# A change to a kernel

A Trainium2 kernel in raw Bass. Each change is traced through the code before it is run; then its result is given, and at the end why.

## The inputs

From the reference program:

~~~python
kernel_name = 'mk_xattn_ffn_d1_seqx_r4_51f25f'
~~~

The reference program's inputs, by name, type and shape:

~~~text
x: float32 [4, 512, 512]
itok_BxS_13_99985: int32 [4, 512]
ctx_2048: float32 [4, 512, 512]
L0_ffn_router_w: float32 [8, 512]
L0_ffn_wg: float32 [8, 512, 512]
L0_ffn_wu: float32 [8, 512, 512]
L0_ffn_wd: float32 [8, 512, 512]
~~~

## The kernel

This version passes the check below. Parts that the changes do not touch are left out, as marked.

~~~python
from contextlib import ExitStack
import concourse.bass as bass
from concourse import mybir
ALU = mybir.AluOpType
ACT = mybir.ActivationFunctionType
X = mybir.AxisListType.X
F32 = mybir.dt.float32
F32R = mybir.dt.float32r
BF16 = mybir.dt.bfloat16
F16 = mybir.dt.float16
I16 = mybir.dt.int16
I32 = mybir.dt.int32
U32 = mybir.dt.uint32
P = 128
N = 2048
D = 512
K = D // P
TILES = N // P
E1, E2 = 4, 8
B1 = TILES + E1 - 1
B2 = TILES + E2 - 1
MATS = 3 * E2
ID_STEP = 25000 // E1
EPS = 1e-5
QMAX = 127.0
MAGIC = 12582912.0
ROW = D + 4
SCALE_COL, OFFSET_COL, STEP_COL, CUBE_COL = range(D, D + 4)
LATE = 2
MADE = 10
DVE_COLS = 1024
RING = 4
WARM_UP1, WARM_UP2 = 20, 9
class At:
    def __init__(self, first, stride=0, turn=None):
        self.first, self.stride, self.turn = first, stride, turn
    def __add__(self, n):
        return At(self.first + n, self.stride, self.turn)
    def __sub__(self, n):
        return self + -n
    def __mul__(self, n):
        return At(self.first * n, self.stride * n, self.turn)
    def __floordiv__(self, n):
        assert self.stride % n == 0
        return At(self.first // n, self.stride // n, self.turn)
    def __mod__(self, n):
        assert self.stride % n == 0
        return self.first % n
    def __ge__(self, n):
        return self.first >= n
    @property
    def v(self):
        return self.first if self.turn is None else self.turn * self.stride + self.first
    def within(self, low, high, turns=1):
        if self.turn is not None:
            assert low <= self.first, (low, self.first)
            return True
        return low <= self.first < high
def run_ticks(eng, first, last, loop_first, unroll, turns, tick):
    for t in range(first, loop_first):
        tick(At(t))
    with eng.Fori(0, turns) as turn:
        for u in range(unroll):
            tick(At(loop_first + u, unroll, turn))
    for t in range(loop_first + unroll * turns, last + 1):
        tick(At(t))
T1_FIRST, T1_LAST, T1_LOOP, T1_UNROLL, T1_TURNS = -2, B1 + 2, 5, 4, 3
T2_FIRST, T2_LAST, T2_LOOP, T2_UNROLL, T2_TURNS = -2, B2 + 3, 4, 4, 4
assert T1_LOOP + T1_UNROLL * T1_TURNS + 1 <= B1
assert T2_LOOP + T2_UNROLL * T2_TURNS + 2 <= B2
def moe_program(nc, x_in, tokens_in, ctx_in, router_in, weights_in, out):
    with ExitStack() as whole:
        stack = [whole]
        def sb(name, shape, dt):
            return stack[-1].enter_context(nc.sbuf_tensor(name, shape, dt))
        def sem(name):
            return whole.enter_context(nc.semaphore(name))
        x1_rows = nc.dram_tensor("x1_rows", [N, ROW], F32).ap()
        bank = [whole.enter_context(nc.psum_tensor(f"bank{i}", [P, D], F32)) for i in range(8)]
        ternary = sb("ternary", [P, MATS * K * D], BF16)
        ident = sb("ident", [P, P], F32)
        before = sb("before", [P, P], F32)
        ones = sb("ones", [P, P], F32)
        iota_i = sb("iota_i", [P, P], I32)
        iota = sb("iota", [P, P], F32)
        iota16 = sb("iota16", [P, P], F16)
        half_powers = sb("half_powers", [P, 2], F32)
        token1 = sb("token1", [P, TILES], F32)
        token1_i = sb("token1_i", [P, TILES], I32)
        token_ids = sb("token_ids", [P, TILES], I32)
        at_least = sb("at_least", [P, (E1 + 1) * TILES], F32)
        member1 = sb("member1", [P, E1 * TILES], F32)
        member2 = sb("member2", [P, E2 * B1], F32)
        scan = sb("scan", [P, E2 * B2], F32)
        earlier = sb("earlier", [P, E2 * B1], F32)
        placed = sb("placed", [P, E2 * B2], F32)
        place = sb("place", [P, B1], F32)
        place_block = sb("place_block", [P, B1], F32)
        place_row = sb("place_row", [P, B1], F32)
        small = sb("small", [P, 10, E2], F32)
        table1 = sb("table1", [P, B1], F32)
        valid1 = sb("valid1", [P, B1], F32)
        choice = sb("choice", [P, B1], F32)
        pad = sb("pad", [P, B2], F32)
        gather1 = sb("gather1", [P, B1], I32)
        store1 = sb("store1", [P, B1], I32)
        gather2 = sb("gather2", [P, B2], I32)
        store2 = sb("store2", [P, B2], I32)
# ... lines 109 to 126 left out
        def sort_vector(dve, link, member, n_exp, n_tiles, n_blocks, tokens, experts, gather, store, hots, lap,
                        meanwhile, before_rows):
            width = n_exp * n_tiles
            m = member[:, 0:width]
            m3 = m.rearrange("p (e t) -> p e t", e=n_exp)
            blocks, blocks_sum, excess, excess_sum, start, lift, part = (small[:, i, 0:n_exp] for i in range(7))
            count_ps = bank[7][:, 256:256 + n_exp]
            dve.tensor_reduce(part, m3, X, ALU.add)
            link(dve.tensor_tensor_scan(scan[:, 0:width], ones_wide[:, 0:width], m, 0.0, ALU.mult, ALU.add))
            link(dve.tensor_tensor(earlier[:, 0:width], scan[:, 0:width], m, ALU.subtract))
            dve.sem_inc(sorting, 1)
            meanwhile()
            dve.wait_ge(sort_pe, 2 * lap + 1)
            link(dve.tensor_scalar(blocks, count_ps, 1.0 / P, 0.5 - 0.5 / P, ALU.mult, ALU.add))
            link(dve.tensor_scalar(blocks, blocks, MAGIC, MAGIC, ALU.add, ALU.subtract))
            link(dve.scalar_tensor_tensor(excess, blocks, float(P), count_ps, ALU.mult, ALU.subtract))
            dve.tensor_tensor_scan(blocks_sum, ones[:, 0:n_exp], blocks, 0.0, ALU.mult, ALU.add)
            link(dve.tensor_tensor_scan(excess_sum, ones[:, 0:n_exp], excess, 0.0, ALU.mult, ALU.add))
            dve.tensor_tensor(start, blocks_sum, blocks, ALU.subtract)
            link(dve.tensor_tensor(lift, excess_sum, excess, ALU.subtract))
            wide = [P, n_exp, n_tiles]
            rank3 = bank[7][:, 0:width].rearrange("p (e t) -> p e t", e=n_exp)
            placed3 = placed[:, 0:width].rearrange("p (e t) -> p e t", e=n_exp)
            link(dve.tensor_tensor(placed3, rank3, small[:, 5, 0:n_exp, None].to_broadcast(wide), ALU.add))
            link(dve.tensor_tensor(placed3, placed3, m3, ALU.mult))
            link(dve.tensor_reduce(place[:, 0:n_tiles], placed[:, 0:width].rearrange("p (e t) -> p t e", e=n_exp),
                                   X, ALU.add))
            link(dve.tensor_scalar(place_block[:, 0:n_tiles], place[:, 0:n_tiles], 1.0 / P, 0.5 / P - 0.5,
                                   ALU.mult, ALU.add))
            link(dve.tensor_scalar(place_block[:, 0:n_tiles], place_block[:, 0:n_tiles], MAGIC, MAGIC,
                                   ALU.add, ALU.subtract))
            dve.scalar_tensor_tensor(place_row[:, 0:n_tiles], place_block[:, 0:n_tiles], -float(P),
                                     place[:, 0:n_tiles], ALU.mult, ALU.add).then_inc(placing, 1)
            row_hot, block_hot = hots
            wide = [P, n_tiles, n_blocks]
            link(dve.tensor_tensor(block_hot[:, :, 0:n_blocks], iota[:, None, 0:n_blocks].to_broadcast(wide),
                                   place_block[:, 0:n_tiles, None].to_broadcast(wide), ALU.is_equal))
            dve.tensor_tensor(block_hot[:, :, 0:n_blocks], block_hot[:, :, 0:n_blocks],
                              tokens[:, 0:n_tiles, None].to_broadcast(wide), ALU.mult)
            before_rows()
            dve.wait_ge(placing, lap + 1)
            for t in range(pool_tiles(n_tiles), n_tiles):
                dve.tensor_scalar(row_hot[:, t, :], iota16[:, :], place_row[:, t:t + 1], None, ALU.is_equal)\
                    .then_inc(hot_ready, 1)
            table_ps = bank[6][:, 0:n_blocks]
            dve.wait_ge(sort_pe, 2 * lap + 2)
            link(dve.tensor_scalar(pad[:, 0:n_blocks], table_ps, 0.0, None, ALU.is_equal))
            link(dve.scalar_tensor_tensor(gather[:, 0:n_blocks], table_ps, -1.0, pad[:, 0:n_blocks],
                                          ALU.add, ALU.add))
            dve.sem_inc(sorted_sem[lap], 1)
            wide = [P, n_blocks, n_exp - 1]
            started = scan[:, 0:n_blocks * (n_exp - 1)].rearrange("p (b e) -> p b e", b=n_blocks)
            link(dve.tensor_tensor(started, iota[:, 0:n_blocks, None].to_broadcast(wide),
                                   small[:, 4:5, 1:n_exp].to_broadcast(wide), ALU.is_ge))
            link(dve.tensor_reduce(expert_f[:, 0:n_blocks], started, X, ALU.add))
            link(dve.tensor_copy(experts[:, 0:n_blocks], expert_f[:, 0:n_blocks]))
            dve.sem_inc(experts_ready, 1)
            link(dve.scalar_tensor_tensor(pad[:, 0:n_blocks], pad[:, 0:n_blocks], float(2 * N), table_ps,
                                          ALU.mult, ALU.add))
            link(dve.tensor_scalar(store[:, 0:n_blocks], pad[:, 0:n_blocks], -1.0, None, ALU.add))
        def pool_tiles(n_tiles):
            return n_tiles * 2 // 7
        def sort_pool(pool, n_tiles, hots, lap):
            pool.wait_ge(placing, lap + 1)
            for t in range(pool_tiles(n_tiles)):
                pool.tensor_scalar(hots[0][:, t, :], iota16[:, :], place_row[:, t:t + 1], None, ALU.is_equal)\
                    .then_inc(pool_hot_ready, 1)
        def warm_up(pe, n):
            for _ in range(n):
                pe.matmul(bank[3][:, :], iota16[:, :], iota16[:, None, :].to_broadcast([P, K, P]), start=True, stop=True)
        def sort_tensor(pe, member, n_exp, n_tiles, n_blocks, hots, tiles_before, lap, meanwhile):
            width = n_exp * n_tiles
            pe.wait_ge(sorting, lap + 1)
            pe.matmul(bank[7][:, 0:width], before[:, :], member[:, 0:width], start=True, stop=False)
            pe.matmul(bank[7][:, 0:width], ones[:, 0:P], earlier[:, 0:width], start=False, stop=True)
            pe.matmul(bank[7][:, 256:256 + n_exp], ones[:, 0:P], small[:, 6, 0:n_exp], start=True,
                      stop=True).then_inc(sort_pe, 1)
            meanwhile()
            row_hot, block_hot = hots
            n_pool = pool_tiles(n_tiles)
            for i in range(n_tiles - n_pool):
                pe.wait_ge(hot_ready, tiles_before - pool_tiles(tiles_before) + i + 1)
                last = pe.matmul(bank[6][:, 0:n_blocks], row_hot[:, n_pool + i, :], block_hot[:, n_pool + i, 0:n_blocks],
                                 start=(i == 0), stop=(i >= n_pool and i == n_tiles - n_pool - 1))
                if i < n_pool:
                    pe.wait_ge(pool_hot_ready, pool_tiles(tiles_before) + i + 1)
                    last = pe.matmul(bank[6][:, 0:n_blocks], row_hot[:, i, :], block_hot[:, i, 0:n_blocks],
                                     start=False, stop=(i == n_tiles - n_pool - 1))
            last.then_inc(sort_pe, 1)
        ones_wide = sb("ones_wide", [P, E2 * B1], F32)
        staged = [sb(f"staged{i}", [P, K * D], F32) for i in range(2)]
# ... lines 218 to 220 left out
        abs_ready, mean_ready, tern, tern_act = (sem(n) for n in ("abs_ready", "mean_ready", "tern", "tern_act"))
        mean_ps = bank[6]
        def step_inverse(dve, b):
            dve.wait_ge(step_ready, (b * 2 + 2).v)
            dve.reciprocal(ln2[b % 2][:, 8:9], row[b % 2][:, STEP_COL:STEP_COL + 1]).then_inc(step_inv, 1)
        def mean_of(dve, m):
            one = bass.ds(m.v, 1)
            dve.wait_ge(mean_ready, (m + 1).v)
            dve.tensor_scalar(w_mean[:, one], mean_ps[:, bass.ds((m + 64).v, 1)], 1.0 / (D * D), EPS,
                              ALU.mult, ALU.max).then_inc(tern, 1)
        def scale_of(dve, m):
            one = bass.ds(m.v, 1)
            dve.wait_ge(tern, (m * 4 + 1).v)
            dve.reciprocal(w_scale[:, one], w_mean[:, one]).then_inc(tern, 1)
        def scale_part(dve, m):
            one = bass.ds(m.v, 1)
            dve.wait_ge(tern, (m * 4 + 2).v)
            dve.tensor_scalar(ternary[:, bass.ds((m * (K * D)).v, DVE_COLS)].bitcast(I16),
                              staged[m % 2][:, 0:DVE_COLS], w_scale[:, one], None,
                              ALU.mult).then_inc(tern, 1)
        def sum_abs(m):
            nc.scalar.wait_ge(staged_in[m % 2], ((m // 2) * 16 + 16).v)
            nc.scalar.activation(ternary[:, bass.ds((m * (K * D)).v, K * D)], staged[m % 2][:, :], ACT.Abs,
                                 accum_out=abs_sum[:, bass.ds(m.v, 1)]).then_inc(abs_ready, 1)
        def sum_mean(pe, m):
            pe.wait_ge(abs_ready, (m + 1).v)
            if m >= 1:
                pe.wait_ge(tern, (m * 4 - 3).v)
            else:
                pe.wait_ge(table_read, 1)
            pe.matmul(mean_ps[:, bass.ds((m + 64).v, 1)], ones[:, 0:P], abs_sum[:, bass.ds(m.v, 1)],
                      start=True, stop=True).then_inc(mean_ready, 1)
        def cut(dve, m, scaled):
            cols = bass.ds((m * (K * D)).v, K * D)
            dve.wait_ge(tern, scaled.v)
            dve.wait_ge(tern_act, (m + 1).v)
            dve.tensor_scalar(ternary[:, cols], ternary[:, cols].bitcast(I16), 1.0, -1.0,
                              ALU.min, ALU.max).then_inc(tern, 1)
        block = whole.enter_context(nc.Block())
        with ExitStack() as inner:
# ... lines 261 to 282 left out
            def spare(matrix, n, dt):
                first = matrix * K * D
                return ternary[:, first:first + n].bitcast(dt)
# ... lines 286 to 301 left out
            router_sum_ready, router_mean_ready, centred = (
                sem(n) for n in ("router_sum_ready", "router_mean_ready", "centred"))
            hT_ps, pT_ps, x1T_ps, y_ps = bank[0], bank[1], bank[2], bank[3]
            a_ps = [bank[4], bank[5]]
            logits_ps = bank[7]
            @block.sync
            def _(sp):
# ... lines 309 to 312 left out
                def load(m):
                    if m >= 2:
                        sp.wait_ge(tern, (m * 4 - 5).v)
                        sp.wait_ge(tern_act, (m - 1).v)
                    sp.dma_start(staged[m % 2][:, :], weights_in[bass.ds(m.v, 1)].rearrange("a p n -> (a p) n"))\
                      .then_inc(staged_in[m % 2], 16)
# ... lines 319 to 326 left out
            def _(pool):
# ... lines 328 to 331 left out
                pool.memset(before[:, :], 0.0).then_inc(made, 1)
                pool.memset(ident[:, :], 0.0).then_inc(made, 1)
                pool.memset(half_powers[:, 0:1], -0.5).then_inc(made, 1)
                pool.memset(half_powers[:, 1:2], 0.5).then_inc(made, 1)
                pool.wait_ge(made, 8)
                pool.affine_select(before[:, :], before[:, :], [[-1, P]], ALU.is_ge, 1.0, base=0,
                                   channel_multiplier=1).then_inc(made, 1)
                pool.affine_select(ident[:, :], ident[:, :], [[-1, P]], ALU.not_equal, 1.0, base=0,
                                   channel_multiplier=1).then_inc(made, 1)
                def gather(b):
                    if b >= RING:
                        pool.wait_ge(x1_ready, (b - (RING - 1)).v)
                        pool.sem_inc(pool_passed, 1)
                    pool.tensor_copy(gather_at[b % RING][:, :], gather1[:, bass.ds(b.v, 1)])\
                        .then_inc(gather_at_ready, 1)
                    pool.wait_ge(gather_at_ready, (b + 1).v)
                    pool.sem_inc(pool_passed, 1)
                    pool.indirect_dma_start(x[b % RING][:, :], None, x_in,
                                            bass.IndirectOffsetOnAxis(ap=gather_at[b % RING][:, :], axis=0),
                                            bounds_check=N - 1, oob_is_err=False)\
                        .then_inc(x_in_sem[b % RING], 16)
                def tick(t):
                    b = t + 1
                    if b.within(0, B1):
# ... lines 356 to 359 left out
                        pool.sem_inc(pool_passed, 1)
                        pool.tensor_scalar(s[:, 0:1], mv1[b % 2][:, 1:2], EPS, None, ALU.add).then_inc(norm1, 1)
                        pool.wait_ge(norm1, (b * 3 + 1).v)
                        pool.sem_inc(pool_passed, 1)
# ... lines 364 to 408 left out
                    if b.within(0, B1):
                        s = ln2[b % 2]
                        pool.wait_ge(squares_ready, (b + 1).v)
                        pool.sem_inc(pool_passed, 1)
                        pool.tensor_scalar(s[:, 3:4], s[:, 2:3], 1.0 / D, EPS, ALU.mult, ALU.add).then_inc(norm2, 1)
                        pool.wait_ge(norm2, (b * 2 + 1).v)
                        pool.wait_ge(largest_ready, (b + 1).v)
# ... lines 416 to 430 left out
            def _(act):
                act.preload_act_table(ACT.Silu)
                for e in range(E1):
                    act.wait_ge(ctx_in_sem[e], 16)
                    nc.scalar.activation(ctx_hi[:, e * K * D:(e + 1) * K * D], ctx_raw[e], ACT.Copy)\
                        .then_inc(ctx_hi_ready, 1)
                def scale_part(m):
                    act.wait_ge(tern, (m * 4 + 2).v)
                    nc.scalar.activation(
                        ternary[:, bass.ds((m * (K * D) + DVE_COLS).v, K * D - DVE_COLS)].bitcast(I16),
                        staged[m % 2][:, DVE_COLS:], ACT.Copy, scale=w_scale[:, bass.ds(m.v, 1)])\
                        .then_inc(tern_act, 1)
                def tick(t):
                    b = t - 1
                    if b.within(0, B1):
                        act.wait_ge(pT_ready, (b + 1).v)
                        nc.scalar.activation(pT_hi[:, :], pT_ps[:, :], ACT.Copy).then_inc(pT_hi_ready, 1)
                    b = t - 2
                    if b.within(0, B1):
# ... lines 450 to 452 left out
                        s = ln2[b % 2]
                        nc.scalar.activation(squares[:, :], row[b % 2][:, 0:D], ACT.Square, bias=s[:, 1:2],
                                             accum_out=s[:, 2:3]).then_inc(squares_ready, 1)
                    b = t + 1
                    if b.within(0, B1):
# ... lines 458 to 460 left out
                        s = ln1[b % 2]
                        nc.scalar.activation(h[:, :], x[b % RING][:, :], ACT.Identity, bias=s[:, 2:3],
                                             scale=s[:, 1:2]).then_inc(h_ready, 1)
                    b = t
# ... lines 465 to 470 left out
                    if b.within(0, B1):
                        act.wait_ge(x1T_ready, (b + 1).v)
                        if b >= 1:
                            act.wait_ge(logits_ready, b.v)
                        nc.scalar.activation(x1T[:, :], x1T_ps[:, :], ACT.Copy).then_inc(x1T_copied, 1)
                    b = t + 1
                    if b.within(0, B1):
                        act.wait_ge(hT_ready, (b + 1).v)
                        if b >= 1:
                            act.wait_ge(a_ready, b.v)
                        nc.scalar.activation(hT_hi[:, :], hT_ps[:, :], ACT.Copy).then_inc(hT_hi_ready, 1)
                    m = t
                    if m.within(0, MATS - LATE):
                        scale_part(m)
                    m = t + 1
                    if m.within(0, MATS):
                        sum_abs(m)
                run_ticks(act, T1_FIRST, T1_LAST, T1_LOOP, T1_UNROLL, T1_TURNS, tick)
            @block.vector
            def _(dve):
                chain = sem("chain1")
                count = [0]
                def link(ins):
                    count[0] += 1
                    ins.then_inc(chain, 1)
                    dve.wait_ge(chain, count[0])
                dve.wait_ge(made, MADE)
                dve.wait_ge(inputs_in, 32)
                dve.tensor_copy(iota[:, :], iota_i[:, :])
                dve.tensor_copy(iota16[:, :], iota_i[:, :])
                link(dve.tensor_copy(token1[:, :], token1_i[:, :]))
                dve.memset(at_least[:, 0:TILES], 1.0)
                dve.memset(at_least[:, E1 * TILES:], 0.0)
                for e in range(1, E1):
                    last = dve.tensor_scalar(at_least[:, e * TILES:(e + 1) * TILES], token_ids[:, :],
                                             float(e * ID_STEP), None, ALU.is_ge)
                link(last)
                link(dve.tensor_tensor(member1[:, :], at_least[:, 0:E1 * TILES], at_least[:, TILES:], ALU.subtract))
                def centre_router():
                    router3 = router[:, :].rearrange("p (k e) -> p k e", k=K)
                    dve.wait_ge(router_mean_ready, 1)
                    link(dve.tensor_scalar(router_sum[:, :], logits_ps[:, 0:E2], 1.0 / D, None, ALU.mult))
                    dve.tensor_tensor(router3, router3, router_sum[:, None, :].to_broadcast([P, K, E2]),
                                      ALU.subtract).then_inc(centred, 1)
                dve.tensor_reduce(router_sum[:, :], router[:, :].rearrange("p (k e) -> p e k", k=K), X,
                                  ALU.add).then_inc(router_sum_ready, 1)
                sort_vector(dve, link, member1, E1, TILES, B1, token1, expert1, gather1, store1, hots1, 0,
                            centre_router, lambda: None)
                link(dve.tensor_copy(table1[:, :], bank[6][:, 0:B1]))
                dve.sem_inc(table_read, 1)
                link(dve.tensor_scalar(valid1[:, :], table1[:, :], 0.0, None, ALU.is_gt))
                def low_halves(e):
                    cols = slice(e * K * D, (e + 1) * K * D)
                    dve.wait_ge(ctx_hi_ready, e + 1)
                    dve.tensor_tensor(ctx_lo[:, cols], ctx_raw[e], ctx_hi[:, cols].bitcast(F32),
                                      ALU.subtract).then_inc(ctx_lo_ready, 1)
                def tick(t):
                    b = t - 2
                    if b.within(0, B1):
# ... lines 530 to 532 left out
                        dve.scalar_tensor_tensor(row[b % 2][:, 0:D], y_ps[:, :], 1.0, x[b % RING][:, :], ALU.mult,
                                                 ALU.add, accum_out=ln2[b % 2][:, 0:1]).then_inc(x1_ready, 1)
                    b = t - 3
                    if b.within(0, B1):
# ... lines 537 to 558 left out
                    if b.within(0, B1):
                        dve.wait_ge(pT_hi_ready, (b + 1).v)
                        if b >= 1:
                            dve.wait_ge(y_ready, b.v)
                        dve.tensor_tensor(pT_lo[:, :], pT_ps[:, :], pT_hi[:, :].bitcast(F32), ALU.subtract)\
                            .then_inc(pT_lo_ready, 1)
                    b = t - 2
# ... lines 566 to 581 left out
                    if b.within(0, B1):
                        dve.wait_ge(hT_hi_ready, (b + 1).v)
                        dve.tensor_tensor(hT_lo[:, :], hT_ps[:, :], hT_hi[:, :].bitcast(F32), ALU.subtract)\
                            .then_inc(hT_lo_ready, 1)
                    b = t + 2
# ... lines 587 to 610 left out
            def _(pe):
# ... lines 612 to 616 left out
                sort_tensor(pe, member1, E1, TILES, B1, hots1, 0, 0, lambda: None)
                def transpose(ps, src):
                    for k in range(K):
                        last = pe.transpose(ps[:, k * P:(k + 1) * P], src[:, k * P:(k + 1) * P], ident[:, :])
                    return last
                def expert_of(b):
                    return pe.value_load(expert1[0:1, bass.ds(b.v, 1)], min_val=0, max_val=E1 - 1)
                def product(ps, hi, lo, e):
                    pairs = [(hi, ctx_hi), (hi, ctx_lo), (lo, ctx_hi)]
                    for n, (left, right) in enumerate(pairs):
                        for k in range(K):
                            last = pe.matmul(ps[:, :], left[:, k * P:(k + 1) * P],
                                             right[:, bass.ds(e * (K * D) + k * D, D)],
                                             start=(n == 0 and k == 0), stop=(n == 2 and k == K - 1))
                    return last
                def tick(t):
                    b = t - 1
# ... lines 634 to 663 left out
                    if b.within(0, B1):
                        e = expert_of(b)
                        pe.wait_ge(pT_lo_ready, (b + 1).v)
                        if b >= 1:
                            pe.wait_ge(x1_ready, b.v)
                        product(y_ps, pT_hi, pT_lo, e).then_inc(y_ready, 1)
                    b = t - 2
                    if b.within(0, B1):
                        pe.wait_ge(x1T_copied, (b + 1).v)
                        if b >= 1:
                            pe.wait_ge(routed, (b * 2).v)
                        for k in range(K):
                            last = pe.matmul(logits_ps[:, 0:E2], x1T[:, k * P:(k + 1) * P],
                                             router[:, k * E2:(k + 1) * E2], start=(k == 0), stop=(k == K - 1))
                        last.then_inc(logits_ready, 1)
                pe.wait_ge(experts_ready, 1)
                tick(At(T1_FIRST))
                warm_up(pe, WARM_UP1)
                run_ticks(pe, T1_FIRST + 1, T1_LAST, T1_LOOP, T1_UNROLL, T1_TURNS, tick)
            stack.pop()
        with ExitStack() as inner:
            stack.append(inner)
            row_hot2 = sb("row_hot2", [P, B1, P], F16)
            block_hot2 = sb("block_hot2", [P, B1, B2], F16)
            hots2 = (row_hot2, block_hot2)
            x1 = sb("x1_slots", [P, B2 * ROW], F32)
            t8 = [sb(f"t8_{i}", [P, D], F32) for i in range(2)]
            qT = [sb(f"qT{i}", [P, D], BF16) for i in range(2)]
            relu = sb("relu", [P, D], F32)
            relu2 = sb("relu2", [P, D], F32)
            prod = [sb(f"prod{i}", [P, D], F32) for i in range(2)]
            r8 = sb("r8", [P, D], F32)
            rT = [sb(f"rT{i}", [P, D], BF16) for i in range(2)]
            fac = [sb(f"fac{i}", [P, 6], F32) for i in range(2)]
            magic = sb("magic", [P, 1], F32)
            gu_mean = sb("gu_mean", [P, E2], F32)
            gu_block = sb("gu_block", [P, B2], F32)
            d_block = sb("d_block", [P, B2], F32)
            out_scale = sb("out_scale", [P, B2], F32)
            d_mean = sb("d_mean", [P, E2], F32)
            x1_in = [sem(f"x1_in{i}") for i in range(2)]
            t8_ready, tT_ready, qT_ready = (sem(n) for n in ("t8_ready", "tT_ready", "qT_ready"))
            g_ready, u_ready, relu_ready, relu2_ready = (sem(n) for n in ("g_ready", "u_ready", "relu_ready", "relu2_ready"))
            size_ready, amax_ready = sem("size_ready"), sem("amax_ready")
            prod_ready, factors, r8_ready, rT_ps_ready, rT_ready = (
                sem(n) for n in ("prod_ready", "factors", "r8_ready", "rT_ps_ready", "rT_ready"))
            d_ready, out_ready, out_done = sem("d_ready"), sem("out_ready"), sem("out_done")
            g_ps, u_ps = [bank[0], bank[1]], [bank[2], bank[3]]
            tT_ps = [bank[4], bank[7]]
            rT_ps, d_ps = bank[5], bank[6]
            def row_of(b, first, n):
                return x1[:, bass.ds((b * ROW + first).v, n)]
            @block.gpsimd
            def _(pool):
                sort_pool(pool, B1, hots2, 1)
                for i in range(2):
                    pool.wait_ge(row_out[i], 16 * ((B1 - i + 1) // 2))
                pool.wait_ge(sorted2, 1)
                for b in range(B2):
                    if b >= 2:
                        pool.wait_ge(x1_in[b % 2], 16 * (b // 2))
                    pool.indirect_dma_start(x1[:, b * ROW:(b + 1) * ROW], None, x1_rows,
                                            bass.IndirectOffsetOnAxis(ap=gather2[:, b:b + 1], axis=0),
                                            bounds_check=N - 1, oob_is_err=False).then_inc(x1_in[b % 2], 16)
                for b in range(B2):
                    pool.wait_ge(out_ready, b + 1)
                    pool.indirect_dma_start(out, bass.IndirectOffsetOnAxis(ap=store2[:, b:b + 1], axis=0),
                                            x1[:, b * ROW:b * ROW + D], None,
                                            bounds_check=N - 1, oob_is_err=False).then_inc(out_done, 16)
                pool.wait_ge(out_done, 16 * B2)
            @block.scalar
            def _(act):
                def late_part(i):
                    m = MATS - LATE + i
                    act.wait_ge(late, 2 * i + 2)
                    nc.scalar.activation(ternary[:, m * K * D:(m + 1) * K * D].bitcast(I16), staged[m % 2][:, :],
                                         ACT.Copy, scale=w_scale[:, m:m + 1]).then_inc(tern_act, 1)
                late_part(0)
                sum_abs(At(MATS - 1))
                late_part(1)
                def tick(t):
                    b = t + 2
                    if b.within(0, B2):
                        act.wait_ge(x1_in[b % 2], ((b // 2) * 16 + 16).v)
                        if b >= 2:
                            act.wait_ge(tT_ready, (b - 1).v)
                        nc.scalar.activation(t8[b % 2][:, :], row_of(b, 0, D), ACT.Identity,
                                             bias=row_of(b, OFFSET_COL, 1),
                                             scale=row_of(b, SCALE_COL, 1)).then_inc(t8_ready, 1)
                    b = t
                    if b.within(0, B2):
                        act.wait_ge(g_ready, (b + 1).v)
                        if b >= 1:
                            act.wait_ge(relu2_ready, b.v)
                        nc.scalar.activation(relu[:, :], g_ps[b % 2][:, :], ACT.Relu).then_inc(relu_ready, 1)
                        act.wait_ge(relu_ready, (b + 1).v)
                        if b >= 1:
                            act.wait_ge(prod_ready, b.v)
                        nc.scalar.activation(relu2[:, :], relu[:, :], ACT.Square).then_inc(relu2_ready, 1)
                    b = t - 2
                    if b.within(0, B2):
                        act.wait_ge(rT_ps_ready, (b + 1).v)
                        if b >= 2:
                            act.wait_ge(d_ready, (b - 1).v)
                        nc.scalar.activation(rT[b % 2][:, :], rT_ps[:, :], ACT.Copy, bias=-MAGIC)\
                            .then_inc(rT_ready, 1)
                    b = t - 1
                    if b.within(0, B2):
                        act.wait_ge(factors, (b * 4 + 4).v)
                        if b >= 1:
                            act.wait_ge(rT_ps_ready, b.v)
                        nc.scalar.activation(r8[:, :], prod[b % 2][:, :], ACT.Identity, bias=magic[:, :],
                                             scale=fac[b % 2][:, 3:4]).then_inc(r8_ready, 1)
                run_ticks(act, T2_FIRST, T2_LAST, T2_LOOP, T2_UNROLL, T2_TURNS, tick)
            @block.vector
            def _(dve):
                chain = sem("chain2")
                count = [0]
                def link(ins):
                    count[0] += 1
                    ins.then_inc(chain, 1)
                    dve.wait_ge(chain, count[0])
                dve.wait_ge(chosen, B1)
                member3 = member2[:, :].rearrange("p (e t) -> p e t", e=E2)
                wide = [P, E2, B1]
                link(dve.tensor_tensor(member3, iota[:, 0:E2, None].to_broadcast(wide),
                                       choice[:, None, :].to_broadcast(wide), ALU.is_equal))
                link(dve.tensor_tensor(member3, member3, valid1[:, None, :].to_broadcast(wide), ALU.mult))
                means = w_mean[:, :].rearrange("p (e k) -> p k e", k=3)
                def last_steps():
                    step_inverse(dve, At(B1 - 1))
                    m = At(MATS - LATE - 1)
                    mean_of(dve, m)
                    scale_of(dve, m)
                    scale_part(dve, m)
                def late_scale(i):
                    one = slice(MATS - LATE + i, MATS - LATE + i + 1)
                    dve.wait_ge(mean_ready, MATS - LATE + i + 1)
                    dve.tensor_scalar(w_mean[:, one], bank[5][:, i:i + 1], 1.0 / (D * D), EPS, ALU.mult, ALU.max)\
                        .then_inc(late, 1)
                    dve.wait_ge(late, 2 * i + 1)
                    dve.reciprocal(w_scale[:, one], w_mean[:, one]).then_inc(late, 1)
                sort_vector(dve, link, member2, E2, B1, B2, table1, expert2, gather2, store2, hots2, 1,
                            last_steps, lambda: late_scale(0))
                late_scale(1)
                dve.memset(magic[:, :], MAGIC)
                link(dve.tensor_tensor(gu_mean[:, :], means[:, 0, :], means[:, 0, :], ALU.mult))
                dve.wait_ge(late, 4)
                dve.tensor_scalar(d_mean[:, :], means[:, 2, :], 1.0 / (QMAX * QMAX), None, ALU.mult)
                link(dve.scalar_tensor_tensor(gu_mean[:, :], gu_mean[:, :], QMAX, means[:, 1, :],
                                              ALU.mult, ALU.mult))
                cut(dve, At(MATS - LATE - 1), At(4 * (MATS - LATE) - 1))
                def late_cut(i):
                    m = MATS - LATE + i
                    dve.wait_ge(tern_act, m + 1)
                    cols = slice(m * K * D, (m + 1) * K * D)
                    dve.tensor_scalar(ternary[:, cols], ternary[:, cols].bitcast(I16), 1.0, -1.0,
                                      ALU.min, ALU.max).then_inc(late, 1)
                late_cut(0)
                wide = [P, B2, E2]
                is_expert = scan[:, 0:B2 * E2].rearrange("p (b e) -> p b e", b=B2)
                picked = placed[:, 0:B2 * E2].rearrange("p (b e) -> p b e", b=B2)
                link(dve.tensor_tensor(is_expert, iota[:, None, 0:E2].to_broadcast(wide),
                                       expert_f[:, 0:B2, None].to_broadcast(wide), ALU.is_equal))
                for mean, by_block in ((gu_mean, gu_block), (d_mean, d_block)):
                    link(dve.tensor_tensor(picked, is_expert, mean[:, None, :].to_broadcast(wide), ALU.mult))
                    link(dve.tensor_reduce(by_block[:, :], picked, X, ALU.add))
                late_cut(1)
                def tick(t):
                    b = t - 1
                    if b.within(0, B2):
                        dve.wait_ge(prod_ready, (b + 1).v)
                        dve.tensor_reduce(fac[b % 2][:, 0:1], prod[b % 2][:, :], X, ALU.max,
                                          apply_absolute_value=True).then_inc(amax_ready, 1)
                    b = t - 4
                    if b.within(0, B2):
                        dve.wait_ge(d_ready, (b + 1).v)
                        dve.wait_ge(factors, (b * 4 + 4).v)
                        dve.scalar_tensor_tensor(row_of(b, 0, D), d_ps[:, :], out_scale[:, bass.ds(b.v, 1)], row_of(b, 0, D),
                                                 ALU.mult, ALU.add).then_inc(out_ready, 1)
                    b = t - 1
                    if b.within(0, B2):
                        f = fac[b % 2]
                        dve.wait_ge(amax_ready, (b + 1).v)
                        dve.wait_ge(size_ready, (b + 1).v)
                        dve.tensor_scalar(f[:, 2:3], f[:, 0:1], f[:, 1:2], QMAX * EPS, ALU.mult, ALU.max)\
                            .then_inc(factors, 1)
                    b = t
                    if b.within(0, B2):
                        dve.tensor_scalar(fac[b % 2][:, 1:2], row_of(b, CUBE_COL, 1), gu_block[:, bass.ds(b.v, 1)], None,
                                          ALU.mult).then_inc(size_ready, 1)
                    b = t - 1
                    if b.within(0, B2):
                        f = fac[b % 2]
                        dve.wait_ge(factors, (b * 4 + 1).v)
                        dve.reciprocal(f[:, 4:5], f[:, 2:3]).then_inc(factors, 1)
                        dve.tensor_scalar(out_scale[:, bass.ds(b.v, 1)], f[:, 2:3], d_block[:, bass.ds(b.v, 1)], None,
                                          ALU.mult).then_inc(factors, 1)
                        dve.wait_ge(factors, (b * 4 + 2).v)
                        dve.tensor_scalar(f[:, 3:4], f[:, 1:2], f[:, 4:5], QMAX, ALU.mult, ALU.mult)\
                            .then_inc(factors, 1)
                    b = t + 1
                    if b.within(0, B2):
                        dve.wait_ge(tT_ready, (b + 1).v)
                        if b >= 2:
                            dve.wait_ge(u_ready, (b - 1).v)
                        dve.tensor_scalar(qT[b % 2][:, :], tT_ps[b % 2][:, :], MAGIC, MAGIC, ALU.add, ALU.subtract)\
                            .then_inc(qT_ready, 1)
                    b = t
                    if b.within(0, B2):
                        dve.wait_ge(u_ready, (b + 1).v)
                        dve.wait_ge(relu2_ready, (b + 1).v)
                        if b >= 2:
                            dve.wait_ge(r8_ready, (b - 1).v)
                        dve.tensor_tensor(prod[b % 2][:, :], u_ps[b % 2][:, :], relu2[:, :], ALU.mult)\
                            .then_inc(prod_ready, 1)
                run_ticks(dve, T2_FIRST, T2_LAST, T2_LOOP, T2_UNROLL, T2_TURNS, tick)
            @block.tensor
            def _(pe):
                def late_mean(i):
                    m = MATS - LATE + i
                    pe.wait_ge(abs_ready, m + 1)
                    if i >= 1:
                        pe.wait_ge(late, 2 * i)
                    pe.matmul(bank[5][:, i:i + 1], ones[:, 0:P], abs_sum[:, m:m + 1], start=True,
                              stop=True).then_inc(mean_ready, 1)
                sort_tensor(pe, member2, E2, B1, B2, hots2, TILES, 1,
                            lambda: late_mean(0))
                late_mean(1)
                def transpose(ps, src):
                    for k in range(K):
                        last = pe.transpose(ps[:, k * P:(k + 1) * P], src[:, k * P:(k + 1) * P], ident[:, :])
                    return last
                def product(ps, left, e, kind):
                    for k in range(K):
                        last = pe.matmul(ps[:, :], left[:, k * P:(k + 1) * P],
                                         ternary[:, bass.ds(e * (3 * K * D) + (kind * K + k) * D, D)],
                                         start=(k == 0), stop=(k == K - 1))
                    return last
                def expert_of(b):
                    return pe.value_load(expert2[0:1, bass.ds(b.v, 1)], min_val=0, max_val=E2 - 1)
                def tick(t):
                    e, e_down = (expert_of(b) if b.within(0, B2) else None for b in (t, t - 3))
                    b = t + 1
                    if b.within(0, B2):
                        pe.wait_ge(t8_ready, (b + 1).v)
                        if b >= 2:
                            pe.wait_ge(qT_ready, (b - 1).v)
                        transpose(tT_ps[b % 2], t8[b % 2]).then_inc(tT_ready, 1)
                    b = t
                    if b.within(0, B2):
                        pe.wait_ge(qT_ready, (b + 1).v)
                        if b >= 2:
                            pe.wait_ge(prod_ready, (b - 1).v)
                        if b.turn is None and b.first == 0:
                            pe.wait_ge(tern, 4 * (MATS - LATE))
                            pe.wait_ge(late, 3 * LATE)
                        product(g_ps[b % 2], qT[b % 2], e, 0).then_inc(g_ready, 1)
                        product(u_ps[b % 2], qT[b % 2], e, 1).then_inc(u_ready, 1)
                    b = t - 2
                    if b.within(0, B2):
                        pe.wait_ge(r8_ready, (b + 1).v)
                        if b >= 1:
                            pe.wait_ge(rT_ready, b.v)
                        transpose(rT_ps, r8).then_inc(rT_ps_ready, 1)
                    b = t - 3
                    if b.within(0, B2):
                        pe.wait_ge(rT_ready, (b + 1).v)
                        if b >= 1:
                            pe.wait_ge(out_ready, b.v)
                        product(d_ps, rT[b % 2], e_down, 2).then_inc(d_ready, 1)
                pe.wait_ge(experts_ready, 2)
                warm_up(pe, WARM_UP2)
                run_ticks(pe, T2_FIRST, T2_LAST, T2_LOOP, T2_UNROLL, T2_TURNS, tick)
            stack.pop()
def kernel(x, itok_BxS_13_99985, ctx_2048, L0_ffn_router_w, L0_ffn_wg, L0_ffn_wu, L0_ffn_wd):
# ... lines 940 to 942 left out
    def chunked(w):
        n = w.shape[0]
        w = w.transpose(0, 2, 1).reshape(n, K, P, w.shape[1])
        return np.ascontiguousarray(w.transpose(0, 2, 1, 3).reshape(n, P, -1))
# ... lines 947 to 955 left out
    args = [nc.dram_tensor(name, a.shape, mybir.dt.from_np(a.dtype), kind="ExternalInput").ap()
            for name, a in arrays.items()]
    out = nc.dram_tensor("out_rows", (N, D), F32, kind="ExternalOutput").ap()
# ... lines 959 to 962 left out
~~~

## The check

Each version is built for the chip and then run in the instruction-level simulator with its race detector on. The run must end, and the outputs must be finite and agree with the reference within bounds. A version can fail by a data race, a semaphore race, a deadlock, NaN or inf, wrong values, a read of memory that it has not written, or a refusal by the build. The simulator fills memory that was never written with NaN and refuses most reads of bytes that still belong to an earlier tile.

## Change 1, to the kernel above

~~~diff
--- before.py
+++ after.py
@@ -79,6 +79,7 @@
         bank = [whole.enter_context(nc.psum_tensor(f"bank{i}", [P, D], F32)) for i in range(8)]
         ternary = sb("ternary", [P, MATS * K * D], BF16)
         ident = sb("ident", [P, P], F32)
+        ident16 = sb("ident16", [P, P], BF16)
         before = sb("before", [P, P], F32)
         ones = sb("ones", [P, P], F32)
         iota_i = sb("iota_i", [P, P], I32)
@@ -498,6 +499,7 @@
                 dve.wait_ge(inputs_in, 32)
                 dve.tensor_copy(iota[:, :], iota_i[:, :])
                 dve.tensor_copy(iota16[:, :], iota_i[:, :])
+                dve.tensor_copy(ident16[:, :], ident[:, :])
                 link(dve.tensor_copy(token1[:, :], token1_i[:, :]))
                 dve.memset(at_least[:, 0:TILES], 1.0)
                 dve.memset(at_least[:, E1 * TILES:], 0.0)
@@ -687,15 +689,14 @@
             block_hot2 = sb("block_hot2", [P, B1, B2], F16)
             hots2 = (row_hot2, block_hot2)
             x1 = sb("x1_slots", [P, B2 * ROW], F32)
-            t8 = [sb(f"t8_{i}", [P, D], F32) for i in range(2)]
+            t8 = [sb(f"t8_{i}", [P, D], I16) for i in range(2)]
             qT = [sb(f"qT{i}", [P, D], BF16) for i in range(2)]
             relu = sb("relu", [P, D], F32)
             relu2 = sb("relu2", [P, D], F32)
             prod = [sb(f"prod{i}", [P, D], F32) for i in range(2)]
-            r8 = sb("r8", [P, D], F32)
+            r8 = sb("r8", [P, D], I16)
             rT = [sb(f"rT{i}", [P, D], BF16) for i in range(2)]
             fac = [sb(f"fac{i}", [P, 6], F32) for i in range(2)]
-            magic = sb("magic", [P, 1], F32)
             gu_mean = sb("gu_mean", [P, E2], F32)
             gu_block = sb("gu_block", [P, B2], F32)
             d_block = sb("d_block", [P, B2], F32)
@@ -709,8 +710,8 @@
                 sem(n) for n in ("prod_ready", "factors", "r8_ready", "rT_ps_ready", "rT_ready"))
             d_ready, out_ready, out_done = sem("d_ready"), sem("out_ready"), sem("out_done")
             g_ps, u_ps = [bank[0], bank[1]], [bank[2], bank[3]]
-            tT_ps = [bank[4], bank[7]]
-            rT_ps, d_ps = bank[5], bank[6]
+            tT_ps = [bank[i][:, 0:D // 2].bitcast(BF16) for i in (4, 7)]
+            rT_ps, d_ps = bank[5][:, 0:D // 2].bitcast(BF16), bank[6]
             def row_of(b, first, n):
                 return x1[:, bass.ds((b * ROW + first).v, n)]
             @block.gpsimd
@@ -765,14 +766,14 @@
                         act.wait_ge(rT_ps_ready, (b + 1).v)
                         if b >= 2:
                             act.wait_ge(d_ready, (b - 1).v)
-                        nc.scalar.activation(rT[b % 2][:, :], rT_ps[:, :], ACT.Copy, bias=-MAGIC)\
+                        nc.scalar.activation(rT[b % 2][:, :], bank[5][:, 0:D // 2].bitcast(I16), ACT.Copy)\
                             .then_inc(rT_ready, 1)
                     b = t - 1
                     if b.within(0, B2):
                         act.wait_ge(factors, (b * 4 + 4).v)
                         if b >= 1:
                             act.wait_ge(rT_ps_ready, b.v)
-                        nc.scalar.activation(r8[:, :], prod[b % 2][:, :], ACT.Identity, bias=magic[:, :],
+                        nc.scalar.activation(r8[:, :], prod[b % 2][:, :], ACT.Copy,
                                              scale=fac[b % 2][:, 3:4]).then_inc(r8_ready, 1)
                 run_ticks(act, T2_FIRST, T2_LAST, T2_LOOP, T2_UNROLL, T2_TURNS, tick)
             @block.vector
@@ -806,7 +807,6 @@
                 sort_vector(dve, link, member2, E2, B1, B2, table1, expert2, gather2, store2, hots2, 1,
                             last_steps, lambda: late_scale(0))
                 late_scale(1)
-                dve.memset(magic[:, :], MAGIC)
                 link(dve.tensor_tensor(gu_mean[:, :], means[:, 0, :], means[:, 0, :], ALU.mult))
                 dve.wait_ge(late, 4)
                 dve.tensor_scalar(d_mean[:, :], means[:, 2, :], 1.0 / (QMAX * QMAX), None, ALU.mult)
@@ -867,8 +867,7 @@
                         dve.wait_ge(tT_ready, (b + 1).v)
                         if b >= 2:
                             dve.wait_ge(u_ready, (b - 1).v)
-                        dve.tensor_scalar(qT[b % 2][:, :], tT_ps[b % 2][:, :], MAGIC, MAGIC, ALU.add, ALU.subtract)\
-                            .then_inc(qT_ready, 1)
+                        dve.tensor_copy(qT[b % 2][:, :], tT_ps[b % 2].bitcast(I16)).then_inc(qT_ready, 1)
                     b = t
                     if b.within(0, B2):
                         dve.wait_ge(u_ready, (b + 1).v)
@@ -892,7 +891,8 @@
                 late_mean(1)
                 def transpose(ps, src):
                     for k in range(K):
-                        last = pe.transpose(ps[:, k * P:(k + 1) * P], src[:, k * P:(k + 1) * P], ident[:, :])
+                        last = pe.transpose(ps[:, k * P:(k + 1) * P], src[:, k * P:(k + 1) * P].bitcast(BF16),
+                                            ident16[:, :])
                     return last
                 def product(ps, left, e, kind):
                     for k in range(K):
~~~

### Trace

1. Hunks in order.
 - `ident16`: new whole-kernel SBUF tensor, `[P, P]` BF16, 256 bytes per partition.
 - Block-1 vector prologue: `dve.tensor_copy(ident16[:, :], ident[:, :])` is added before the linked `token1` copy.
 - `t8` (two slots) and `r8`: F32 becomes I16. `magic` is gone.
 - `tT_ps` becomes BF16 views of the first 256 fp32 columns of banks 4 and 7, and `rT_ps` the same of bank 5.
 - Scalar: `rT` is copied from bank 5 as I16 without the `-MAGIC` bias. `r8` is made by `ACT.Copy` with scale only.
 - Vector: `magic` memset removed. `qT` is a `tensor_copy` from an I16 view.
 - Tensor, block 2: `transpose` takes `src` bitcast to BF16 and `ident16`.

2. Who orders `ident16`? The source `ident` is written by a pool memset and then by `affine_select`. The pool waits for `made` at 8 and both selects increment it, reaching 10. The vector engine runs `dve.wait_ge(made, MADE)` with MADE = 10 first, so the copy reads a finished identity. The first reader is the block-2 `transpose`. The copy carries no increment, but the Trainium skill (PSUM page) gives the vector queue as strict FIFO, and its vector page says that the next op does not start until the pipe empties. The linked `token1` copy behind it, then `sorting` and `experts_ready`, reach the tensor engine, which waits `pe.wait_ge(experts_ready, 2)` before the block-2 ticks. `ident16` is never rewritten.

3. Do the chain counts move? The new copy and the removed memset are both outside `link(...)`, and `link` counts its own calls. No wait goes with the memset. Its old neighbours are `late_scale(1)`, which writes `w_mean` column 23, and the `gu_mean` product, which reads columns 0, 3, ..., 21. Column 21 was finished through `mean_of` and the `tern` wait in `scale_of`. The read of columns 22 and 23 comes after `dve.wait_ge(late, 4)`. Removing the memset exposes nothing.

4. Space. Block 1 grows by 256 bytes. Its total cannot be formed, since its inner tensors are left out. Block 2 shrinks: `t8` by 2048 bytes in all, `r8` by 1024, `magic` by its padding. No build fault is shown in the printed lines.

5. PSUM views. `bank[4][:, 0:256].bitcast(BF16)` is 512 elements of 2 bytes, 1024 bytes inside one 2 KiB bank. Slices start at 0, 128, 256 and 384 elements, byte offsets 0, 256, 512 and 768. Each has unit step and even length and starts on a 4-byte boundary. Two-slot word writes therefore land at their own addresses. The output dtype equals the input dtype, BF16, as a transpose must have. Each transpose overwrites, so four in one bank do not add.

6. Legality of the reads. `tensor_copy` and `activation` read PSUM as I16 at even addresses, which any element-aligned dtype may do, and both write SBUF. `ACT.Copy` with a `[P, 1]` scale pointer is already the form in `scale_part`. No engine but the tensor engine writes these narrow PSUM views.

7. Slots and waits by hand.
 - b = 0: scalar writes `t8[0]` and `t8_ready` becomes 1. Tensor waits for 1 and writes bank 4, and `tT_ready` becomes 1. Vector waits for 1 and reads bank 4 as I16 into `qT[0]`.
 - b = 2: scalar waits for `tT_ready` at 1 before it rewrites `t8[0]`. Tensor waits for `qT_ready` at 1 before it rewrites bank 4.
 - b = 10, in the loop: scalar waits for `tT_ready` at 9, the transpose of b = 8.
 - b = 22, the last: `t8_ready` 23, slot 0, bank 4, `tT_ready` at 21 before it.
 - `r8`, b = 1: scalar waits for `rT_ps_ready` at 1. Tensor waits for `rT_ready` at 1 before it rewrites bank 5.
 The ranges only shrink, and every handover keeps its semaphore.

8. Bank reuse from earlier. Bank 5 holds the two `late_mean` columns. They are read by `late_scale`, which increments `late`, and tensor waits for `late` at 6 at b = 0, ahead of the first `rT_ps` write at t = 2. Bank 7 is first used for b = 1 at t = 0. The sort's reads of bank 7 end before `placing`, while `experts_ready` at 2 comes later on the vector queue. That handover holds.

9. Numbers before the transpose. `t8` was unrounded fp32, rounded after the transpose by `MAGIC`. It is now rounded by the write to I16. Both the old clamp range of 127 and the exactness of integers up to 256 in BF16 keep `qT` right. The same float-to-I16 conversion already makes the ternary weights. For `r8`, product times scale is rounded to fp32 and then to an integer, where one fused rounding stood. Only near-ties can differ by one step in 127. These conversions are not a failure.

10. What does the tensor engine read as BF16? `src[...].bitcast(BF16)` reinterprets integer bits. The integer 5 is 0x0005, a BF16 subnormal. The integer -1 is 0xFFFF, and -127 is 0xFF81. BF16 has its exponent in bits 14 to 7; in 0xFF81 through 0xFFFF all eight are ones and the mantissa is nonzero. So every negative value from -127 to -1 is a NaN as BF16. `t8` is a scaled activation with an offset taken off, so about half of its nonzero elements are negative. `r8` takes the sign of `u`, which is also mixed.

11. Does that NaN matter? If the transpose moves bits, bank 4 receives 0xFFFF unchanged, the I16 readers recover -1, and the arithmetic is right. The skill says that a transpose writes the input dtype uncast, which favours a plain move; it does not state that NaN or subnormal patterns survive. It also describes the operation as a matmul against an identity. If products are formed, NaN times 0 is NaN and spreads over the output. Either way, the instruction's operand and result, typed BF16, contain NaN. The check counts NaN on the way and not only in an output. The first such event is the transpose of `t8[0]` for b = 0, on every schedule. The F32 version held only finite numbers here.

12. Weighing. Ordering, slots, banks, alignment and dtypes close by steps 2 to 8, and rounding by step 9. The one open fault is the BF16 view of negative integers, certain in its bits; what remains uncertain is whether a bit-moving transpose is exempt from the NaN test. If it is exempt, the version is right, with `tT_ready` and the I16 view closing the read. The forecast leans to NaN met at the first block-2 transpose, with a pass as the close alternative.

Verdict before the run: it produces NaN or inf (chance of passing: 46 in 100).

### Result

The version passed the check.

## Why change 1 passed

A near version failed with a data race:

~~~text
RaceCondition: Single-core race (core 0)
READ(ident16) without proper synchronization with prior op WRITE(ident16) which is DVE instruction #398, but this READ is only synchronized with DVE instructions through #397.
Prior Instruction I-4131 : DVE TensorCopy out=[dt.bfloat16@ident16_set:[[128, 128], [1, 128]]] in=[dt.float32@ident_set:[[128, 128], [1, 128]]] 
Current Instruction I-4589 :  PE Matmult wait:S[t8_ready]>=1 out=[dt.bfloat16@bank4_set:[[1024, 128], [1, 128]]] in=[dt.bfloat16@ident16_set:[[128, 128], [1, 128]], dt.bfloat16@t8_0_set:[[512, 128], [1, 128]]] start_tensor_calc=True stop_tensor_calc=True is_transpose=True tile_size=(128, 128) tile_position=(0, 0) 
~~~

From that version to this one:

~~~diff
--- before.py
+++ after.py
@@ -80,4 +80,5 @@
         ternary = sb("ternary", [P, MATS * K * D], BF16)
         ident = sb("ident", [P, P], F32)
+        ident16 = sb("ident16", [P, P], BF16)
         before = sb("before", [P, P], F32)
         ones = sb("ones", [P, P], F32)
@@ -499,4 +500,5 @@
                 dve.tensor_copy(iota[:, :], iota_i[:, :])
                 dve.tensor_copy(iota16[:, :], iota_i[:, :])
+                dve.tensor_copy(ident16[:, :], ident[:, :])
                 link(dve.tensor_copy(token1[:, :], token1_i[:, :]))
                 dve.memset(at_least[:, 0:TILES], 1.0)
@@ -696,5 +698,4 @@
             rT = [sb(f"rT{i}", [P, D], BF16) for i in range(2)]
             fac = [sb(f"fac{i}", [P, 6], F32) for i in range(2)]
-            ident16 = sb("ident16", [P, P], BF16)
             gu_mean = sb("gu_mean", [P, E2], F32)
             gu_block = sb("gu_block", [P, B2], F32)
@@ -807,5 +808,4 @@
                             last_steps, lambda: late_scale(0))
                 late_scale(1)
-                dve.tensor_copy(ident16[:, :], ident[:, :])
                 link(dve.tensor_tensor(gu_mean[:, :], means[:, 0, :], means[:, 0, :], ALU.mult))
                 dve.wait_ge(late, 4)
~~~

The riskiest new access is the read of `ident16` by the block-2 `transpose`. The rule, from the message, is that a cross-engine read must be synchronized past its writer.

In the near version, `dve.tensor_copy(ident16[:, :], ident[:, :])` stood after `late_scale(1)` with no increment. The message names it as DVE #398, while the PE Matmult, waiting on `t8_ready` at 1, is synchronized only through #397. The likely path is that `late_part(1)` waits for `late` at 4, met by the reciprocal just before the copy. The scalar engine then writes `t8` and raises `t8_ready`, so the copy falls one instruction outside.

Here the copy stands before `link(dve.tensor_copy(token1[:, :], token1_i[:, :]))`. Later vector operations raise `sorting` and `experts_ready`, and PE runs `pe.wait_ge(experts_ready, 2)` before its block-2 ticks. `dve.wait_ge(made, MADE)` covers the source. Allocation beside `ident` keeps the tensor alive across both blocks.

The other risk was negative I16 values viewed as BF16 NaN patterns. The pass shows that the simulator carried them acceptably. The skill says that transposes write the input dtype uncast. The chip was not run.

The trace in hindsight. Step 11 went wrong. It assumed that "The check counts NaN on the way" applies to bit patterns being transposed. The printed code pointed the other way: both consumers, `tT_ps[b % 2].bitcast(I16)` and `bank[5][:, 0:D // 2].bitcast(I16)`, use integers, so no arithmetic is meant on the BF16 view. The skill's uncast, never-accumulating transpose supports a move of slots.

Step 2 did close the real ordering risk, through `experts_ready`. Its use of the pipe drain as support was weak, since the skill warns that the drain is not a data-visibility fence. The later completion-attached increments and waits carry the argument.

Step 9 speaks of an "old clamp range of 127", yet no clamp on `t8` is printed. The removed lines only add and subtract `MAGIC`. The recounted figures of steps 5, 7 and 8 hold.

To carry over. When integers pass through a float-typed transpose, treat it separately from arithmetic and check that every consumer restores the integer view.
